# A change to a kernel

A Trainium2 kernel in Tile. Each change is traced through the code before it is run; then its result is given, and at the end why.

## The inputs

From the reference program:

~~~python
kernel_name = 'mk_conv_seq_d2_conv_nhwc256_111516'
def setup_inputs(seed: int = 0):
    np.random.seed(seed)
    _w = jnp.asarray
    def _rec_inputs():
        import jax
        import jax.numpy as jnp
        _gk = jax.random.key(seed)
        x = -0.0005207 + 1.001 * jax.random.normal(jax.random.fold_in(_gk, 1), (8, 32, 32, 256), jnp.float32)
        return x
    x = _rec_inputs()
    def _L0_conv_setup():
        import jax, jax.numpy as jnp
        import numpy as np
        N_CHANNELS = 256
        N_HEADS = 4
        key = jax.random.key(seed)
        k_x, k_qkv, k_out, k_b = jax.random.split(key, 4)
        C, h = (N_CHANNELS, N_HEADS)
        x = jax.random.normal(k_x, (8, 32, 32, C), dtype=jnp.float32)
        W_qkv = jax.random.normal(k_qkv, (C, h * C * 3), dtype=jnp.float32) * C ** (-0.5)
        W_out = jax.random.normal(k_out, (h * C, C), dtype=jnp.float32) * (h * C) ** (-0.5)
        b_out = jnp.zeros((C,), dtype=jnp.float32)
        return {'x': x, 'W_qkv': W_qkv, 'W_out': W_out, 'b_out': b_out}
    _L0_conv_all = _L0_conv_setup()
    _L0_conv_in = {k: v for k, v in _L0_conv_all.items() if k in ('W_qkv', 'W_out', 'b_out', )}
    del _L0_conv_all
    def _L1_conv_setup():
        import jax, jax.numpy as jnp
        import numpy as np
        key = jax.random.key(seed)
        ks = jax.random.split(key, 8)
        B, H, W, C = (4, 64, 64, 256)
        Ck = C // 8
        x = jax.random.normal(ks[0], (B, H, W, C), dtype=jnp.float32)
        Wf = jax.random.normal(ks[1], (C, Ck), dtype=jnp.float32) * (1.0 / np.sqrt(C))
        Wg = jax.random.normal(ks[2], (C, Ck), dtype=jnp.float32) * (1.0 / np.sqrt(C))
        Wh = jax.random.normal(ks[3], (C, C), dtype=jnp.float32) * (1.0 / np.sqrt(C))
        bf = jnp.zeros((Ck,), dtype=jnp.float32)
        bg = jnp.zeros((Ck,), dtype=jnp.float32)
        bh = jnp.zeros((C,), dtype=jnp.float32)
        gamma = jax.random.normal(ks[4], (), dtype=jnp.float32) * 0.1
        return {'x': x, 'Wf': Wf, 'bf': bf, 'Wg': Wg, 'bg': bg, 'Wh': Wh, 'bh': bh, 'gamma': gamma}
    _L1_conv_all = _L1_conv_setup()
    _L1_conv_in = {k: v for k, v in _L1_conv_all.items() if k in ('Wf', 'bf', 'Wg', 'bg', 'Wh', 'bh', 'gamma', )}
    del _L1_conv_all
    return {
        "x": x,
        "L0_conv_W_qkv": _L0_conv_in["W_qkv"],
        "L0_conv_W_out": _L0_conv_in["W_out"],
        "L0_conv_b_out": _L0_conv_in["b_out"],
        "L1_conv_Wf": _L1_conv_in["Wf"],
        "L1_conv_bf": _L1_conv_in["bf"],
        "L1_conv_Wg": _L1_conv_in["Wg"],
        "L1_conv_bg": _L1_conv_in["bg"],
        "L1_conv_Wh": _L1_conv_in["Wh"],
        "L1_conv_bh": _L1_conv_in["bh"],
        "L1_conv_gamma": _L1_conv_in["gamma"],
    }
~~~

## The kernel

This version passes the check below.

~~~python
from contextlib import ExitStack
from functools import partial
import concourse.bass as bass
import concourse.tile as tile
from concourse import mybir
from concourse.bass import ts
from concourse import bass_isa
from concourse.masks import make_identity
from concourse._compat import with_exitstack
F32 = mybir.dt.float32
AF = mybir.ActivationFunctionType
ALU = mybir.AluOpType
AX = mybir.AxisListType
PSUM = bass.MemoryType.PSUM
P = 128
@with_exitstack
def kernel_body(
    ctx: ExitStack,
    tc: tile.TileContext,
    x: bass.AP,
    w_qkv: bass.AP,
    w_out: bass.AP,
    b_out: bass.AP,
    w_f: bass.AP,
    b_f: bass.AP,
    w_g: bass.AP,
    b_g: bass.AP,
    w_h: bass.AP,
    b_h: bass.AP,
    gamma: bass.AP,
    out: bass.AP,
):
    nc = tc.nc
    B, H, W, C = x.shape
    N = H * W
    HEADS = w_qkv.shape[1] // (3 * C)
    CK = w_f.shape[1]
    CC = C // P
    NT = N // P
    NB = 512
    NBLK = N // NB
    HT = NB // P
    CV = C + 4
    SCALE = C ** (-0.5)
    x_v = x.rearrange("b h w c -> b (h w) c").rearrange("b (k p t) c -> b p k (t c)", p=P, t=HT)
    out_v = out.rearrange("b h w c -> b (h w) c").rearrange("b (k p t) c -> b p k (t c)", p=P, t=HT)
    const = ctx.enter_context(tc.tile_pool(name="const", bufs=1))
    sb1 = ctx.enter_context(tc.tile_pool(name="sb1", bufs=1))
    sb2 = ctx.enter_context(tc.tile_pool(name="sb2", bufs=2))
    sb3 = ctx.enter_context(tc.tile_pool(name="sb3", bufs=3))
    HB = NB // 2
    HN = N // 2
    small = ctx.enter_context(tc.tile_pool(name="small", bufs=8))
    ps_s = ctx.enter_context(tc.tile_pool(name="ps_s", bufs=4, space=PSUM))
    ps_m = ctx.enter_context(tc.tile_pool(name="ps_m", bufs=2, space=PSUM))
    ps_a = ctx.enter_context(tc.tile_pool(name="ps_a", bufs=2, space=PSUM))
    ctx.enter_context(tc.manual_schedule(engines={mybir.EngineType.PE}))
    rows = {}
    def load_x(b):
        t = sb2.tile([P, NT, C], F32, tag="rows", name=f"x_{b}")
        for k in range(NBLK):
            nc.sync.dma_start(
                t[:, ts(k, HT), :].rearrange("p t c -> p (t c)"), x_v[b][:, k, :]
            )
        rows[b] = t
    load_x(0)
    ident = const.tile([P, P], F32, tag="ident", name="ident")
    make_identity(nc, ident)
    wqkv_v = w_qkv.rearrange("(cc p) d -> p cc d", p=P)
    wout_v = w_out.rearrange("(k p) c -> p k c", p=P)
    wh_sb = const.tile([P, CC, C], F32, tag="wh", name="wh_sb")
    wfg_sb = const.tile([P, CC, P], F32, tag="wfg", name="wfg_sb")
    bout_sb = const.tile([P, C], F32, tag="bout", name="bout_sb")
    bfg_sb = const.tile([P, 1], F32, tag="bfg", name="bfg_sb")
    bh_sb = const.tile([P, C], F32, tag="bh", name="bh_sb")
    gamma_sb = const.tile([P, 1], F32, tag="gamma", name="gamma_sb")
    def load_rest():
        with nc.allow_non_contiguous_dma(reason="small bias vectors, loaded once"):
            nc.sync.dma_start(bout_sb, b_out.partition_broadcast(P))
            for r in range(P // CK):
                w, bias = (w_f, b_f) if r < P // CK // 2 else (w_g, b_g)
                nc.sync.dma_start(
                    wfg_sb[:, :, ts(r, CK)], w.rearrange("(cc p) k -> p cc k", p=P)
                )
                nc.sync.dma_start(bfg_sb[ts(r, CK), :], bias.unsqueeze(1))
            nc.sync.dma_start(wh_sb, w_h.rearrange("(cc p) d -> p cc d", p=P))
            nc.sync.dma_start(bh_sb, b_h.partition_broadcast(P))
            nc.sync.dma_start(gamma_sb, gamma.partition_broadcast(P))
        nc.vector.tensor_scalar(bh_sb, bh_sb, gamma_sb, None, ALU.mult)
    def copy_on(i, dst, src):
        if i % 2 == 0:
            nc.vector.tensor_copy(dst, src)
        else:
            nc.scalar.copy(dst, src)
    folded = {}
    weights = {}
    wblocks = {}
    def load_weights(pair):
        t = sb3.tile([P, NT, NB], F32, tag="s", name=f"w_{pair}").rearrange("p j i -> p (j i)")
        nw, no = CC * 3 * C, CC * C
        for i in range(2):
            h = 2 * pair + i
            w = t[:, i * nw : (i + 1) * nw].rearrange("p (c d) -> p c d", c=CC)
            wo = t[:, 2 * nw + i * no : 2 * nw + (i + 1) * no].rearrange(
                "p (c d) -> p c d", c=CC
            )
            nc.scalar.dma_start(w, wqkv_v[:, :, ts(h, 3 * C)])
            nc.scalar.dma_start(wo, wout_v[:, ts(h, CC), :])
            weights[h] = w, wo
    def sum_a(eng, sums, a11, a12, a21, a22):
        s1, s2, s3, s4 = sums
        eng.tensor_tensor(s1, a21, a22, ALU.add)
        eng.tensor_tensor(s2, s1, a11, ALU.subtract)
        eng.tensor_tensor(s3, a11, a21, ALU.subtract)
        eng.tensor_tensor(s4, a12, s2, ALU.subtract)
    def sum_b(eng, sums, b11, b12, b21, b22):
        t2, t3, t4 = sums
        eng.tensor_tensor(t3, b22, b12, ALU.subtract)
        eng.tensor_tensor(b12, b12, b11, ALU.subtract)
        eng.tensor_tensor(t2, b22, b12, ALU.subtract)
        eng.tensor_tensor(t4, b21, t2, ALU.subtract)
    def seven(name, parts, operands, outs, after=None):
        banks, sbs = {}, {}
        def bank(k):
            banks[k] = ps_s.tile([P, NB], F32, tag="ps", name=f"ps{k}_{name}")
        def product(k, number, first=False):
            for i in range(parts):
                lhsT, rhs = operands(number, i)
                nc.tensor.matmul(
                    banks[k][:, ts(i, NB // parts)],
                    lhsT=lhsT,
                    rhs=rhs,
                    start=first and i == 0,
                    stop=True,
                    skip_group_check=True,
                )
        def scratch(k):
            sbs[k] = sb2.tile([P, NB], F32, tag=k, name=f"{k}_{name}")
            return sbs[k]
        def shaped(ap):
            return ap.rearrange("p (k i) -> p k i", k=parts)
        def add(dst, k, other):
            nc.vector.tensor_tensor(dst, shaped(banks[k]), shaped(other), ALU.add)
        def one():
            for k, number in (("x", 1), ("y", 6), ("z", 5)):
                bank(k)
                product(k, number, True)
            nc.scalar.copy(scratch("e1"), banks["x"])
            add(shaped(scratch("u2")), "y", sbs["e1"])
        def two():
            product("x", 2)
            product("y", 7)
            nc.scalar.copy(outs["11"](), shaped(banks["x"]))
            add(shaped(scratch("u3")), "y", sbs["e1"])
            add(outs["22"](), "z", sbs["u3"])
        def three():
            product("y", 4)
            product("z", 3)
            add(outs["21"](), "y", sbs["e1"])
            add(outs["12"](), "z", sbs["u2"])
            if after is not None:
                after()
        return [one, two, three]
    def fold_weights(h):
        wT = []
        folded[h] = []
        def turn(i, what):
            w, _ = weights[h]
            pt = ps_m.tile([P, NB], F32, tag="pm", name=f"pw{what}_{h}")
            for d in range(CC):
                for c in range(CC):
                    nc.tensor.transpose(
                        pt[:, d * C + c * P : d * C + (c + 1) * P],
                        w[:, c, i * C + d * P : i * C + (d + 1) * P],
                        ident,
                    )
            t = sb2.tile([P, NB], F32, tag=("e1", "u2", "u3")[i], name=f"w{what}T_{h}")
            copy_on(i, t, pt)
            wT.append(t.rearrange("p (d c) -> p d c", d=CC))
        def multiply(i, what):
            wqT, wkT, wvT = wT
            pm = ps_m.tile([P, NB], F32, tag="pm", name=f"p{what}_{h}")
            for c in range(CC):
                for d in range(CC):
                    nc.tensor.matmul(
                        pm[:, ts(c, C)],
                        lhsT=(wqT, wvT)[i][:, d, ts(c, P)],
                        rhs=wkT[:, d, :] if i == 0 else weights[h][1][:, d, :],
                        start=(d == 0),
                        stop=(d == CC - 1),
                    )
            t = const.tile([P, CC, C], F32, tag=f"{what}{h}", name=f"{what}{h}")
            copy_on(i, t.rearrange("p c e -> p (c e)"), pm)
            folded[h].append(t)
            if i == 0:
                sums = const.tile([P, 3, P], F32, tag=f"wt{h}", name=f"wt{h}")
                blocks = [t[:, c, ts(e, P)] for c in range(CC) for e in range(CC)]
                sum_b(nc.gpsimd, [sums[:, k, :] for k in range(3)], *blocks)
                b11, b12, b21, b22 = blocks
                wblocks[h] = dict(
                    zip((1, 2, 3, 4, 5, 6, 7), (b11, b21, b22, sums[:, 2, :], b12,
                                                sums[:, 0, :], sums[:, 1, :]))
                )
        tasks = [partial(turn, i, what) for i, what in enumerate(("q", "k", "v"))]
        tasks += [partial(multiply, i, what) for i, what in enumerate(("wqk", "wvo"))]
        return tasks
    xT_of, xblocks = {}, {}
    def transpose_rows(b, layer):
        def task(k, c):
            if (b, layer) not in xT_of:
                xT_of[b, layer] = sb2.tile([P, CC, N], F32, tag="xT", name=f"x{layer}T_{b}")
            pt = ps_m.tile([P, NB], F32, tag="pm", name=f"px{layer}_{b}_{k}_{c}")
            for t in range(HT):
                nc.tensor.transpose(
                    pt[:, ts(t, P)], rows[b][:, k * HT + t, ts(c, P)], ident
                )
            copy_on(c, xT_of[b, layer][:, c, ts(k, NB)], pt)
            if layer == 0 and (k, c) == (NBLK - 1, CC - 1):
                xT = xT_of[b, 0]
                sums = sb2.tile([P, 4, HN], F32, tag="xs", name=f"xs_{b}")
                a11, a12, a21, a22 = [xT[:, c, ts(k, HN)] for k in range(2) for c in range(CC)]
                s1, s2, s3, s4 = [sums[:, i, :] for i in range(4)]
                sum_a(nc.gpsimd, (s1, s2, s3, s4), a11, a12, a21, a22)
                xblocks[b] = dict(
                    zip((1, 2, 3, 4, 5, 6, 7), (a11, a12, s4, a22, s1, s2, s3))
                )
        return [partial(task, k, c) for k in range(NBLK) for c in range(CC)]
    def project_T(name, w, width, src, evacuate):
        def task(k, d):
            m = min(P, width - d * P)
            pm = ps_m.tile([P, NB], F32, tag="pm", name=f"pm_{name}_{d}_{k}")
            for c in range(CC):
                nc.tensor.matmul(
                    pm[:m],
                    lhsT=w()[:, c, d * P : d * P + m],
                    rhs=src()[:, c, ts(k, NB)],
                    start=(c == 0),
                    stop=(c == CC - 1),
                )
            evacuate(d, k, pm[:m])
        return [
            partial(task, k, d) for k in range(NBLK) for d in range((width + P - 1) // P)
        ]
    def project_rows(name, w, src, evacuate):
        def task(t2):
            pm = ps_m.tile([P, NB], F32, tag="pm", name=f"pr_{name}_{t2}")
            for j in range(2):
                for c in range(CC):
                    nc.tensor.matmul(
                        pm[:, ts(j, C)],
                        lhsT=src()[:, c, ts(2 * t2 + j, P)],
                        rhs=w()[:, c, :],
                        start=(c == 0),
                        stop=(c == CC - 1),
                    )
            evacuate(t2, pm.rearrange("p (t c) -> p t c", c=C))
        return [partial(task, t2) for t2 in range(NT // 2)]
    def values_tile(name):
        v = sb2.tile([P, NT, CV], F32, tag="v", name=name)
        nc.gpsimd.memset(v[:, :, C : C + 1], 1.0)
        return v
    class Layer0:
        scale = SCALE
        def __init__(self, b, h):
            self.b, self.h, self.name = b, h, f"{b}_{h}"
            self.s = {}
        def early(self):
            return transpose_rows(self.b, 0) if self.h == 0 else []
        def queries(self):
            b, h = self.b, self.h
            def quarter(d, k):
                if d == 0 and k == 0:
                    self.q = sb2.tile([P, CC, N], F32, tag="q", name=f"q_{self.name}")
                return self.q[:, d, ts(k, HN)].unsqueeze(1)
            def after():
                sums = sb2.tile([P, 3, NBLK, HB], F32, tag="qs", name=f"qs_{self.name}")
                q = self.q.rearrange("p c (k e i) -> p c e k i", k=NBLK, e=2)
                blocks = [q[:, c, e] for c in range(CC) for e in range(2)]
                sum_b(nc.gpsimd, [sums[:, k] for k in range(3)], *blocks)
                b11, b12, b21, b22 = blocks
                self.blocks = dict(
                    zip((1, 2, 3, 4, 5, 6, 7),
                        (b11, b21, b22, sums[:, 2], b12, sums[:, 0], sums[:, 1]))
                )
            return seven(
                f"q_{self.name}", 1,
                lambda number, i: (wblocks[h][number], xblocks[b][number]),
                {
                    "11": lambda: quarter(0, 0), "12": lambda: quarter(1, 0),
                    "21": lambda: quarter(0, 1), "22": lambda: quarter(1, 1),
                },
                after,
            )
        def scores(self, blk):
            n = f"{self.name}_{blk}"
            half = NT // 2
            soft = Softmax(self, blk)
            tasks = []
            for g in range(0, half, 2):
                def out(j, e, g=g):
                    return soft.tile()[:, j * half + g : j * half + g + 2, ts(e, HB)]
                tasks += seven(
                    f"{n}_{g}", 2,
                    lambda number, i, g=g: (
                        xblocks[self.b][number][:, ts(g + i, P)],
                        self.blocks[number][:, blk, :],
                    ),
                    {
                        "11": partial(out, 0, 0), "12": partial(out, 0, 1),
                        "21": partial(out, 1, 0), "22": partial(out, 1, 1),
                    },
                    partial(soft.have, [(g, g + 2), (half + g, half + g + 2)]),
                )
            return tasks
        def store_v(self, t2, pm):
            v = self.v[:, 2 * t2 : 2 * t2 + 2, :C]
            if self.h == 0:
                nc.vector.tensor_tensor(
                    v, pm, bout_sb.unsqueeze(1).broadcast_to([P, 2, C]), ALU.add
                )
            else:
                copy_on(t2, v, pm)
        def values(self):
            def start():
                self.v = values_tile(f"v_{self.name}")
            return [start] + project_rows(
                f"v_{self.name}", lambda: folded[self.h][1], lambda: xT_of[self.b, 0],
                self.store_v,
            )
        def done(self, blk):
            pass
    class Layer1:
        scale = 1.0
        def __init__(self, b):
            self.b, self.name = b, f"{b}_l1"
            self.s = {}
        def store_fg(self, d, k, pm):
            low, high, n = slice(0, P // 2), slice(P // 2, P), ts(k, NB)
            for dst, own, other in ((self.f, low, high), (self.g, high, low)):
                nc.scalar.activation(dst[own, n], pm[own], AF.Identity, bias=bfg_sb[own])
                nc.vector.tensor_copy(dst[other, n], dst[own, n])
        def early(self):
            return transpose_rows(self.b, 1)
        def queries(self):
            b = self.b
            def start():
                self.f = sb1.tile([P, N], F32, tag="f", name=f"f_{b}")
                self.g = sb1.tile([P, N], F32, tag="g", name=f"g_{b}")
            return [start] + project_T(
                f"fg_{b}", lambda: wfg_sb, P, lambda: xT_of[b, 1], self.store_fg
            )
        def values(self):
            def start():
                self.v = values_tile(f"v_{self.name}")
            return [start] + project_rows(
                f"v_{self.name}", lambda: wh_sb, lambda: xT_of[self.b, 1],
                lambda t2, pm: nc.vector.scalar_tensor_tensor(
                    self.v[:, 2 * t2 : 2 * t2 + 2, :C], pm, gamma_sb,
                    bh_sb.unsqueeze(1).broadcast_to([P, 2, C]), ALU.mult, ALU.add,
                ),
            )
        def scores(self, blk):
            n = f"{self.name}_{blk}"
            four = P // CK
            soft = Softmax(self, blk)
            def task(j0):
                pms = []
                for r in range(four):
                    pm = ps_s.tile([P, NB], F32, tag="ps", name=f"ps_{n}_{j0 + r}")
                    nc.tensor.matmul(
                        pm,
                        lhsT=self.f[ts(r, CK), ts(j0 + r, P)],
                        rhs=self.g[ts(r, CK), ts(blk, NB)],
                        start=True,
                        stop=True,
                    )
                    pms.append(pm)
                for r, pm in enumerate(pms):
                    nc.scalar.copy(soft.tile()[:, j0 + r, :], pm)
                soft.have([(j0, j0 + 2), (j0 + 2, j0 + four)])
            return [partial(task, j0) for j0 in range(0, NT, four)]
        def done(self, blk):
            nc.sync.dma_start(
                out_v[self.b][:, blk, :],
                rows[self.b][:, ts(blk, HT), :].rearrange("p t c -> p (t c)"),
            )
    class Softmax:
        def __init__(self, a, blk):
            self.a, self.blk, self.n = a, blk, f"{a.name}_{blk}"
            self.m = []
        def tile(self):
            if self.blk not in self.a.s:
                self.a.s[self.blk] = sb3.tile([P, NT, NB], F32, tag="s", name=f"s_{self.n}")
            return self.a.s[self.blk]
        def have(self, pairs):
            s, m, n = self.tile(), self.m, self.n
            t = sb1.tile([P, 2, NB], F32, tag=f"m{len(m)}", name=f"m{len(m)}_{n}")
            nc.vector.tensor_tensor(t, *[s[:, lo:hi, :] for lo, hi in pairs], ALU.max)
            m.append(t)
            if len(m) < 2:
                return
            nc.vector.tensor_tensor(m[0], m[0], m[1], ALU.max)
            smax = sb2.tile([P, NB], F32, tag="smax", name=f"smax_{n}")
            nc.vector.tensor_tensor(smax, m[0][:, 0, :], m[0][:, 1, :], ALU.max)
            cmax = sb2.tile([P, NB], F32, tag="cmax", name=f"cmax_{n}")
            nc.gpsimd.partition_all_reduce(cmax, smax, P, bass_isa.ReduceOp.max)
            for k in range(4):
                part = s[:, ts(k, NT // 4), :]
                nc.vector.tensor_tensor(
                    part, part, cmax.unsqueeze(1).broadcast_to([P, NT // 4, NB]),
                    ALU.subtract,
                )
                nc.scalar.activation(part, part, AF.Exp, scale=self.a.scale)
    def values(a, blk):
        def task(ti):
            p, v = a.s[blk], a.v
            pm = ps_a.tile([P, NB], F32, tag="pa", name=f"pa_{a.name}_{blk}_{ti}")
            for j in range(NT):
                nc.tensor.matmul(
                    pm[:, : C + 1],
                    lhsT=p[:, j, ts(ti, P)],
                    rhs=v[:, j, : C + 1],
                    start=(j == 0),
                    stop=(j == NT - 1),
                )
            r = small.tile([P, 1], F32, tag="r", name=f"r_{a.name}_{blk}_{ti}")
            nc.vector.reciprocal(r, pm[:, C : C + 1])
            acc = rows[a.b][:, blk * HT + ti, :]
            nc.vector.scalar_tensor_tensor(acc, pm[:, :C], r, acc, ALU.mult, ALU.add)
            if ti == HT - 1:
                a.done(blk)
        return [partial(task, ti) for ti in range(HT)]
    def weave(*lists):
        at = [((i + 0.5) / len(l), k, t) for k, l in enumerate(lists) for i, t in enumerate(l)]
        for _, _, t in sorted(at, key=lambda x: x[:2]):
            t()
    order = []
    for b in range(B):
        for h in range(HEADS):
            order.append(Layer0(b, h))
            if b > 0 and h == (1 if b < B - 1 else HEADS - 1):
                order.append(Layer1(b - 1))
    final = Layer1(B - 1)
    load_weights(0)
    load_rest()
    load_weights(1)
    first = order[0]
    weave(first.early() + fold_weights(0) + fold_weights(1) + first.queries())
    due = []
    for i, a in enumerate(order):
        nxt = order[i + 1] if i + 1 < len(order) else None
        if isinstance(a, Layer0) and a.h == HEADS - 1 and a.b + 1 < B:
            load_x(a.b + 1)
        early, queries = ([], []) if nxt is None else (nxt.early(), nxt.queries())
        if i == 0:
            early = [t for h in range(2, HEADS) for t in fold_weights(h)]
        own = a.values()
        for blk in range(NBLK):
            main = a.scores(blk)
            fill = [values(*due.pop(0)) if len(due) == 2 else []]
            n = len(own) // NBLK
            fill.append(own[n:] if blk else own[:n])
            if blk == 0:
                fill.append(early)
            elif isinstance(nxt, Layer0):
                n = len(main) // 2
                main = main[:n] + queries + main[n:]
            else:
                fill.append(queries)
            weave(main, *fill)
            due.append((a, blk))
    weave(values(*due[0]), final.early() + final.queries())
    weave([t for blk in range(NBLK) for t in final.scores(blk)], final.values())
    weave(values(*due[1]))
    for blk in range(NBLK):
        weave(values(final, blk))
_INS = [
    "x",
    "L0_conv_W_qkv", "L0_conv_W_out", "L0_conv_b_out",
    "L1_conv_Wf", "L1_conv_bf", "L1_conv_Wg", "L1_conv_bg",
    "L1_conv_Wh", "L1_conv_bh", "L1_conv_gamma",
]
_OUTS = [((8, 32, 32, 256), "float32")]
def kernel(**inputs):
    import numpy as _np
    import concourse.bacc as _bacc
    import concourse.tile as _tile
    from concourse import mybir as _mybir
    from concourse.bass_utils import run_bass_kernel_spmd as _run
    nc = _bacc.Bacc("TRN2", target_bir_lowering=False, num_devices=1)
    arrays, args = {}, []
    for name in _INS:
        a = _np.ascontiguousarray(inputs[name])
        arrays[f"in_{name}_dram"] = a
        args.append(nc.dram_tensor(f"in_{name}_dram", a.shape, _mybir.dt.from_np(a.dtype), kind="ExternalInput").ap())
    for i, (shape, dtype) in enumerate(_OUTS):
        dt = _mybir.dt.from_np(_np.dtype(dtype))
        args.append(nc.dram_tensor(f"out_{i}_dram", shape, dt, kind="ExternalOutput").ap())
    with _tile.TileContext(nc) as tc:
        kernel_body(tc, *args)
    r = _run(nc, [arrays], core_ids=[0])
    got = tuple(r.results[0][f"out_{i}_dram"] for i in range(len(_OUTS)))
    return got[0]
~~~

## The check

Each version is built for the chip and then run in the instruction-level simulator with its race detector on. The run must end, and the outputs must be finite and agree with the reference within bounds. A version can fail by a data race, a semaphore race, a deadlock, NaN or inf, wrong values, a read of memory that it has not written, or a refusal by the build. The simulator fills memory that was never written with NaN and refuses most reads of bytes that still belong to an earlier tile. Tile gives a tile its slot at its first write; tiles of one tag take their slots in the order in which the code first writes them, while other ready work may be reordered; a deadlock over slots is found when the kernel is built.

## Change 1, to the kernel above

~~~diff
--- before.py
+++ after.py
@@ -54,7 +54,9 @@
     ps_s = ctx.enter_context(tc.tile_pool(name="ps_s", bufs=4, space=PSUM))
     ps_m = ctx.enter_context(tc.tile_pool(name="ps_m", bufs=2, space=PSUM))
     ps_a = ctx.enter_context(tc.tile_pool(name="ps_a", bufs=2, space=PSUM))
-    ctx.enter_context(tc.manual_schedule(engines={mybir.EngineType.PE}))
+    ctx.enter_context(tc.manual_schedule(
+            engines={mybir.EngineType.PE, mybir.EngineType.DVE, mybir.EngineType.Activation}
+        ))
     rows = {}
     def load_x(b):
         t = sb2.tile([P, NT, C], F32, tag="rows", name=f"x_{b}")
@@ -107,18 +109,24 @@
             nc.scalar.dma_start(w, wqkv_v[:, :, ts(h, 3 * C)])
             nc.scalar.dma_start(wo, wout_v[:, ts(h, CC), :])
             weights[h] = w, wo
-    def sum_a(eng, sums, a11, a12, a21, a22):
+    def sum_a(sums, a11, a12, a21, a22):
+        tt = nc.vector.tensor_tensor
         s1, s2, s3, s4 = sums
-        eng.tensor_tensor(s1, a21, a22, ALU.add)
-        eng.tensor_tensor(s2, s1, a11, ALU.subtract)
-        eng.tensor_tensor(s3, a11, a21, ALU.subtract)
-        eng.tensor_tensor(s4, a12, s2, ALU.subtract)
-    def sum_b(eng, sums, b11, b12, b21, b22):
+        return [
+            partial(tt, s1, a21, a22, ALU.add),
+            partial(tt, s2, s1, a11, ALU.subtract),
+            partial(tt, s3, a11, a21, ALU.subtract),
+            partial(tt, s4, a12, s2, ALU.subtract),
+        ]
+    def sum_b(sums, b11, b12, b21, b22):
+        tt = nc.vector.tensor_tensor
         t2, t3, t4 = sums
-        eng.tensor_tensor(t3, b22, b12, ALU.subtract)
-        eng.tensor_tensor(b12, b12, b11, ALU.subtract)
-        eng.tensor_tensor(t2, b22, b12, ALU.subtract)
-        eng.tensor_tensor(t4, b21, t2, ALU.subtract)
+        return [
+            partial(tt, t3, b22, b12, ALU.subtract),
+            partial(tt, b12, b12, b11, ALU.subtract),
+            partial(tt, t2, b22, b12, ALU.subtract),
+            partial(tt, t4, b21, t2, ALU.subtract),
+        ]
     def seven(name, parts, operands, outs, after=None):
         banks, sbs = {}, {}
         def bank(k):
@@ -195,7 +203,8 @@
             if i == 0:
                 sums = const.tile([P, 3, P], F32, tag=f"wt{h}", name=f"wt{h}")
                 blocks = [t[:, c, ts(e, P)] for c in range(CC) for e in range(CC)]
-                sum_b(nc.gpsimd, [sums[:, k, :] for k in range(3)], *blocks)
+                for piece in sum_b([sums[:, k, :] for k in range(3)], *blocks):
+                    piece()
                 b11, b12, b21, b22 = blocks
                 wblocks[h] = dict(
                     zip((1, 2, 3, 4, 5, 6, 7), (b11, b21, b22, sums[:, 2, :], b12,
@@ -220,7 +229,8 @@
                 sums = sb2.tile([P, 4, HN], F32, tag="xs", name=f"xs_{b}")
                 a11, a12, a21, a22 = [xT[:, c, ts(k, HN)] for k in range(2) for c in range(CC)]
                 s1, s2, s3, s4 = [sums[:, i, :] for i in range(4)]
-                sum_a(nc.gpsimd, (s1, s2, s3, s4), a11, a12, a21, a22)
+                for piece in sum_a((s1, s2, s3, s4), a11, a12, a21, a22):
+                    piece()
                 xblocks[b] = dict(
                     zip((1, 2, 3, 4, 5, 6, 7), (a11, a12, s4, a22, s1, s2, s3))
                 )
@@ -276,13 +286,15 @@
                 sums = sb2.tile([P, 3, NBLK, HB], F32, tag="qs", name=f"qs_{self.name}")
                 q = self.q.rearrange("p c (k e i) -> p c e k i", k=NBLK, e=2)
                 blocks = [q[:, c, e] for c in range(CC) for e in range(2)]
-                sum_b(nc.gpsimd, [sums[:, k] for k in range(3)], *blocks)
+                self.pieces = sum_b([sums[:, k] for k in range(3)], *blocks)
                 b11, b12, b21, b22 = blocks
                 self.blocks = dict(
                     zip((1, 2, 3, 4, 5, 6, 7),
                         (b11, b21, b22, sums[:, 2], b12, sums[:, 0], sums[:, 1]))
                 )
-            return seven(
+            def piece(k):
+                self.pieces[k]()
+            return [partial(piece, k) for k in range(4)], seven(
                 f"q_{self.name}", 1,
                 lambda number, i: (wblocks[h][number], xblocks[b][number]),
                 {
@@ -346,7 +358,7 @@
             def start():
                 self.f = sb1.tile([P, N], F32, tag="f", name=f"f_{b}")
                 self.g = sb1.tile([P, N], F32, tag="g", name=f"g_{b}")
-            return [start] + project_T(
+            return [], [start] + project_T(
                 f"fg_{b}", lambda: wfg_sb, P, lambda: xT_of[b, 1], self.store_fg
             )
         def values(self):
@@ -384,6 +396,11 @@
                 out_v[self.b][:, blk, :],
                 rows[self.b][:, ts(blk, HT), :].rearrange("p t c -> p (t c)"),
             )
+    pieces = []
+    def taken():
+        p = list(pieces)
+        pieces.clear()
+        return p
     class Softmax:
         def __init__(self, a, blk):
             self.a, self.blk, self.n = a, blk, f"{a.name}_{blk}"
@@ -404,13 +421,18 @@
             nc.vector.tensor_tensor(smax, m[0][:, 0, :], m[0][:, 1, :], ALU.max)
             cmax = sb2.tile([P, NB], F32, tag="cmax", name=f"cmax_{n}")
             nc.gpsimd.partition_all_reduce(cmax, smax, P, bass_isa.ReduceOp.max)
-            for k in range(4):
-                part = s[:, ts(k, NT // 4), :]
-                nc.vector.tensor_tensor(
-                    part, part, cmax.unsqueeze(1).broadcast_to([P, NT // 4, NB]),
-                    ALU.subtract,
-                )
-                nc.scalar.activation(part, part, AF.Exp, scale=self.a.scale)
+            parts = [s[:, ts(k, NT // 4), :] for k in range(4)]
+            def piece(k):
+                if k < 4:
+                    nc.vector.tensor_tensor(
+                        parts[k], parts[k], cmax.unsqueeze(1).broadcast_to([P, NT // 4, NB]),
+                        ALU.subtract,
+                    )
+                if k > 0:
+                    nc.scalar.activation(
+                        parts[k - 1], parts[k - 1], AF.Exp, scale=self.a.scale
+                    )
+            pieces.extend(partial(piece, k) for k in range(5))
     def values(a, blk):
         def task(ti):
             p, v = a.s[blk], a.v
@@ -445,35 +467,39 @@
     load_rest()
     load_weights(1)
     first = order[0]
-    weave(first.early() + fold_weights(0) + fold_weights(1) + first.queries())
+    sums, queries = first.queries()
+    weave(first.early() + fold_weights(0) + fold_weights(1) + queries + sums)
     due = []
     for i, a in enumerate(order):
         nxt = order[i + 1] if i + 1 < len(order) else None
         if isinstance(a, Layer0) and a.h == HEADS - 1 and a.b + 1 < B:
             load_x(a.b + 1)
-        early, queries = ([], []) if nxt is None else (nxt.early(), nxt.queries())
+        early = [] if nxt is None else nxt.early()
+        sums, queries = ([], []) if nxt is None else nxt.queries()
         if i == 0:
             early = [t for h in range(2, HEADS) for t in fold_weights(h)]
         own = a.values()
         for blk in range(NBLK):
             main = a.scores(blk)
-            fill = [values(*due.pop(0)) if len(due) == 2 else []]
+            fill = [values(*due.pop(0)) if len(due) == 2 else [], taken()]
             n = len(own) // NBLK
             fill.append(own[n:] if blk else own[:n])
             if blk == 0:
                 fill.append(early)
             elif isinstance(nxt, Layer0):
-                n = len(main) // 2
+                n = len(main) // 3
                 main = main[:n] + queries + main[n:]
+                fill.append([lambda: None] * 5 + sums)
             else:
                 fill.append(queries)
             weave(main, *fill)
             due.append((a, blk))
-    weave(values(*due[0]), final.early() + final.queries())
-    weave([t for blk in range(NBLK) for t in final.scores(blk)], final.values())
-    weave(values(*due[1]))
-    for blk in range(NBLK):
-        weave(values(final, blk))
+    _, queries = final.queries()
+    weave(values(*due[0]), final.early() + queries, taken())
+    weave(final.scores(0), values(*due[1]), final.values())
+    weave(final.scores(1), taken())
+    weave(values(final, 0), taken())
+    weave(values(final, 1))
 _INS = [
     "x",
     "L0_conv_W_qkv", "L0_conv_W_out", "L0_conv_b_out",
~~~

### Trace

1. The diff, hunk by hunk.
- `manual_schedule` now covers PE, DVE and Activation. Those three engines run in written order.
- `sum_a` and `sum_b` lose `eng`, move from GpSimd to `nc.vector`, and return four partials each. They touch `wt{h}`, `xs` and `qs`.
- `fold_weights` and `transpose_rows` call their four partials at once.
- `Layer0.queries` stores `self.pieces` in `after` and returns `(sums, tasks)`. `Layer1.queries` returns `[], tasks`.
- `pieces` and `taken()` are new. `Softmax.have` queues five partials in place of its loop over `s` (tag `s`, three slots).
- The driver unpacks the pair, adds `taken()` to `fill`, changes the split of `main` from `len(main) // 2` to `len(main) // 3`, and adds `[lambda: None] * 5 + sums`.
- The tail is rewoven.

2. Operands of the moved sums. B=8, H=W=32, C=256, so N=1024, CC=2, NT=8, NB=512, NBLK=2, HT=4, HB=256 and HN=512. All blocks are F32 in SBUF on 128 partitions starting at partition 0, and VectorE reads and writes SBUF. `b12 = b12 - b11` is an exact elementwise overwrite, and `tensor_tensor` has no 2-port mode by the Trainium skill's VectorE page, so the two halves are not swapped in time. The operands are legal.

3. Are `self.pieces[k]` and `xblocks` set before use in the first weave? It is one list: `first.early() + fold_weights(0) + fold_weights(1) + queries + sums`. `early` ends with task (1,1), which sets `xblocks[0]`. `fold_weights(0)` sets `wblocks[0]`. `queries` is `[one, two, three]`, and `three` calls `after`, which sets `self.pieces`. The four sums follow. The names exist in time.

4. Softmax pieces. `have` runs twice per block for Layer0: at g=0 it fills m0 and returns, at g=2 it fills m1 and queues five partials. Piece 0 subtracts part 0, pieces 1 to 3 subtract part k and take the exp of part k-1, and piece 4 takes the exp of part 3. So each exp follows its own subtract. Partials from block t are taken when block t+1's `fill` is built, and `values` of block t is popped at t+2, when `due` holds two. The exps are therefore written before the matmuls that read them.

5. Slots of tag `s`. At block t, s[t] is being written, s[t-1] is being exponentiated and s[t-2] is being read: three of three. s[t+1] needs s[t-2], whose last reader is in weave t. At the start, `load_weights(0)` and `(1)` hold two slots and s[0] takes the third. s[1] needs the slot of weights 0, last read in the first weave, and s[2] needs the slot of weights 1, last read by the folds of heads 2 and 3 at i=0, blk 0. This tag does not block.

6. The split of `main`, with i=0, blk=1. `a` is Layer0(0,0) and `nxt` is Layer0(0,1), so `isinstance(nxt, Layer0)` holds. In `scores`, half = 4 and `range(0, half, 2)` gives g = 0 and 2. Each adds the three tasks of `seven`, so `len(main)` is 6. The old n was 3, the boundary between the two groups. The new n is 6 // 3 = 2, so `main[:2]` is `[one, two]` of group g=0. The woven list becomes A.one, A.two, Q.one, Q.two, Q.three, A.three, then the g=2 group. `weave` sorts by (i+0.5)/9 and keeps a list's own order.

7. Do the new sums find `self.pieces`? The fill has 9 entries, with sums at 5.5/9 to 8.5/9. Q.three is index 4 in `main`, at 4.5/9, so `after` has run by then. That is in order as written.

8. Does the split inside a group fit in `ps_s`, which has `bufs=4` and one tag `ps`?
- A.one: `for k, number in (("x", 1), ("y", 6), ("z", 5))` makes A.x, A.y and A.z, each F32 [128, 512], a whole 2 KiB bank. Three slots are taken.
- A.two: `product("x", 2)`, then `nc.scalar.copy(outs["11"](), shaped(banks["x"]))` is the last read of A.x. A.x is released. A.y and A.z still have `product("y", 4)`, `product("z", 3)` and two adds pending, all in A.three.
- Q.one: Q.x takes the fourth slot and Q.y the one A.x left. Now A.y, A.z, Q.x and Q.y hold all four.
- Q.one continues: Q.z needs a slot for `product("z", 5, True)`.

9. Can any of the four be released before Q.z's first matmul? Q.x's last read is the copy in Q.two and Q.y's is the add to `outs["21"]` in Q.three, both of which need matmuls written after Q.one. A.y and A.z end in A.three, whose matmuls are written after Q.three. PE is under `manual_schedule`, as it was before, so those matmuls cannot be moved ahead of the Q.z matmul. The PE stands at Q.z for a slot, and every holder waits for a later PE instruction. This is a cycle whatever slot is handed out first.

10. Could `weave` put A.three earlier through another list? A.three occurs only in `main`, at index 5 of 9. The other fills (values of an earlier block in `ps_a`, row projections in `ps_m`, pieces, sums) use no `ps` bank and release none. Nothing opens the cycle.

11. Was an earlier point already stuck? At blk 0 `main` is unsplit: group g=2 takes slot 4 and A.x's slot, and its z takes the slot of A.y, which A.three (written earlier) frees. That is sound, so i=0, blk=1 is the first such place. When `a` is Layer1, `main` has 2 tasks and n = 0, so queries come first and whole. The cycle recurs at every Layer0 followed by a Layer0.

12. The tail, briefly. `weave(values(*due[0]), ..., taken())` takes the last block's pieces before `values(*due[1])` is written in the next weave. `final.scores(1)` is woven with the pieces of final block 0, and `values(final, 0)` follows with those of block 1. The order is whole.

13. Weighing. Pieces, sums and `s` slots stay in order. The fault is the split at `len(main) // 3`, which opens a second group of three `ps` banks while two of the first are still live, five needed against four, with the PE order fixed. It holds on every schedule and is met while slots are assigned, before any value is computed. The forecast is a deadlock over the `ps` slots, found by the build.

Verdict before the run: it deadlocks (chance of passing: 3 in 100).

### Result

The version deadlocked.

~~~text
DeadlockException: Deadlock detected!
Tile v_0_2_849 (needed by I-850, InstMemset from kernel.py::270) is waiting for a slot of tag 'v' of pool 'sb2' (bufs=2); all of that tag's slots are held by v_0_0_290, v_0_1_557.
Tile x_2_2556 (needed by I-2557, InstDMACopy from kernel.py::64) is waiting for a slot of tag 'rows' of pool 'sb2' (bufs=2); all of that tag's slots are held by x_0_81, x_1_1106.
Tile psz_q_0_1_439 (needed by I-440, InstMatmult from kernel.py::137) is waiting for a slot of tag 'ps' of pool 'ps_s' (bufs=4); all of that tag's slots are held by psx_q_0_1_435, psy_0_0_1_0_409, psy_q_0_1_437, psz_0_0_1_0_412.
If the tiles on a line above must be live at the same time, raise bufs= for their tag or give some of them another tag.
  line 525, in kernel: with _tile.TileContext(nc) as tc:
~~~

## Trying a fix

Steps 8 and 9 found this fault: `psz_q_0_1_439` is Q.z; `psy_0_0_1_0_409`, `psz_0_0_1_0_412` are A.y, A.z; `psx_q_0_1_435`, `psy_q_0_1_437` fill `bufs=4`. The split must not fall inside a Layer0 group, yet stay 0 for Layer1, whose queries must precede `sums`.

~~~diff
--- before.py
+++ after.py
@@ -488,5 +488,5 @@
                 fill.append(early)
             elif isinstance(nxt, Layer0):
-                n = len(main) // 3
+                n = len(main) // 6 * 3
                 main = main[:n] + queries + main[n:]
                 fill.append([lambda: None] * 5 + sums)
~~~

Six tasks give n = 3, so A.three frees its banks before Q.one. Q.three and the first sum then tie at 5.5/9, and `main`, list 0, goes first. Layer1's two tasks still give n = 0, with Q.three at 2.5/5 before 5.5/9. The `v` and `rows` waits look downstream, since the last uses of one holder of each, `v_0_0_290` and `x_0_81`, are written earlier. No tile is added. A hidden fault from the fixed DVE and Activation order is the remaining risk, and looks small. Chance of passing: 90 in 100.

The patched version passed the check.

The pass confirms that three tasks ahead of the queries keep the `ps` banks within four, and the check found no second fault; the patched version was not run on a chip. The patch cures the fault. It gives up the earlier splice for Layer0 blocks, where n is 3 again, and keeps the change's n = 0 for Layer1 blocks. The code shows no other place to mend.

## Why change 1 failed

A task list may be spliced into another under a fixed PE order only where the tiles whose last uses wait for PE work written after the splice and the most tiles that the inserted group must hold at one time fit the tag's `bufs` together. The rule follows from the slot allocation and from `manual_schedule`, which already held PE in written order. Before the change, `len(main) // 2` protected these lines: for a Layer0 block it fell on the boundary between two groups of `seven`.

On a chip. The build stops while the instructions are being ordered, so no program exists and nothing reaches a chip.

The trace in hindsight. Steps 6, 8 and 9 decided it, and they hold: the split falls inside a group, and every slot's holder waits for a later PE instruction. The first result settles that the slot cycle arises and stops the build. The order of pieces, sums and tail in steps 3, 4 and 12 was not run in the failing version; the patched version keeps those lines and passed. Step 7 places the sums behind the queries' `three` by one position. In the patched version the two tie at 5.5/9, and the list index in the sort key keeps `three` first. No second fault was named, and no step rested on left-out lines.

To carry over. When a change moves the point where one task list is spliced into another under a fixed PE order, count, for each tag that both use, the tiles whose release waits for PE work after the splice plus the most that the inserted group must hold at one time, and compare that with the tag's `bufs`.
